# Deeper state-buffer rotation, smaller gate scratch, and retuned background scheduling in the fused adaLN, selective-scan and MoE kernel

A Trainium2 kernel in raw Bass, reviewed for correctness before it was run.

## The reference

~~~python
import numpy as np
import jax
import jax.numpy as jnp
def _softmax(x, axis=-1):
    return jax.nn.softmax(x, axis=axis)
def _gelu(x):
    return jax.nn.gelu(x, approximate=True)
def _silu(x):
    return jax.nn.silu(x)
def _sigmoid(x):
    return jax.nn.sigmoid(x)
def _layernorm(x, axis=-1, eps=1e-05):
    m = jnp.mean(x, axis=axis, keepdims=True)
    v = jnp.var(x, axis=axis, keepdims=True)
    return (x - m) / jnp.sqrt(v + eps)
def _scatter_add(tgt, idx, src, axis=0):
    return tgt.at[idx].add(src)
def _segment_sum(src, seg, n):
    return jax.ops.segment_sum(src, seg, n)
kernel_name = 'mk_adaln_d1_jaxref_r4_9f0040'
def setup_inputs(seed: int=0):
    np.random.seed(seed)
    _w = jnp.asarray
    def _L0_attn_setup():
        import jax, jax.numpy as jnp
        import numpy as np
        D_INNER = 256
        STATE = 16
        DT_RANK = 64
        def _combine(carry, nxt):
            a1, b1 = carry
            a2, b2 = nxt
            return (a1 * a2, a2 * b1 + b2)
        key = jax.random.key(seed)
        k_u, k_x, k_dt, k_b = jax.random.split(key, 4)
        u = jax.random.normal(k_u, (2, 512, D_INNER), dtype=jnp.float32)
        A_log = jnp.broadcast_to(jnp.log(jnp.arange(1, STATE + 1, dtype=jnp.float32))[None, :], (D_INNER, STATE))
        W_x = jax.random.normal(k_x, (DT_RANK + 2 * STATE, D_INNER), dtype=jnp.float32) * 0.02
        W_dt = jax.random.normal(k_dt, (D_INNER, DT_RANK), dtype=jnp.float32) * 0.02
        dt_init = jnp.exp(jax.random.uniform(k_b, (D_INNER,), dtype=jnp.float32) * (np.log(0.1) - np.log(0.001)) + np.log(0.001))
        b_dt = dt_init + jnp.log(-jnp.expm1(-dt_init))
        D_param = jnp.ones((D_INNER,), dtype=jnp.float32)
        return {'u': u, 'A_log': A_log, 'W_x': W_x, 'W_dt': W_dt, 'b_dt': b_dt, 'D_param': D_param}
    _L0_attn_in = _L0_attn_setup()
    def _L0_ffn_setup():
        import jax, jax.numpy as jnp
        import numpy as np
        TOP_K = 2
        key = jax.random.key(seed)
        k1, k2, k3 = jax.random.split(key, 3)
        B, S, H, E = (4, 512, 256, 8)
        hidden_states = jax.random.normal(k1, (B, S, H), dtype=jnp.float32)
        Wg = jax.random.normal(k2, (H, E), dtype=jnp.float32) * H ** (-0.5)
        We = jax.random.normal(k3, (E, H, H), dtype=jnp.float32) * H ** (-0.5)
        be = jnp.zeros((E, H), dtype=jnp.float32)
        return {'hidden_states': hidden_states, 'Wg': Wg, 'We': We, 'be': be}
    _L0_ffn_in = _L0_ffn_setup()
    _L0_c = _w((lambda *s: np.random.randn(*s).astype(np.float32) * 0.05)(8, 256))
    _L0_wmod = _w((lambda *s: np.random.randn(*s).astype(np.float32) * 0.05)(256, 6 * 256) * 256 ** (-0.5))
    _d = {'L0_attn_u': _L0_attn_in['u'], 'L0_attn_A_log': _L0_attn_in['A_log'], 'L0_attn_W_x': _L0_attn_in['W_x'], 'L0_attn_W_dt': _L0_attn_in['W_dt'], 'L0_attn_b_dt': _L0_attn_in['b_dt'], 'L0_attn_D_param': _L0_attn_in['D_param'], 'L0_ffn_Wg': _L0_ffn_in['Wg'], 'L0_ffn_We': _L0_ffn_in['We'], 'L0_ffn_be': _L0_ffn_in['be'], 'L0_c': _L0_c, 'L0_wmod': _L0_wmod}
    _x0 = _d['L0_attn_u']
    _d['L0_attn_u'] = jax.random.normal(jax.random.fold_in(jax.random.key(seed), 1), (8, 1024, 256), dtype=_x0.dtype)
    del _x0
    return _d
def reference(L0_attn_u, L0_attn_A_log, L0_attn_W_x, L0_attn_W_dt, L0_attn_b_dt, L0_attn_D_param, L0_ffn_Wg, L0_ffn_We, L0_ffn_be, L0_c, L0_wmod):
    def _L0_attn_ref(u, A_log, W_x, W_dt, b_dt, D_param):
        import jax, jax.numpy as jnp
        import numpy as np
        D_INNER = 256
        STATE = 16
        DT_RANK = 64
        def _combine(carry, nxt):
            a1, b1 = carry
            a2, b2 = nxt
            return (a1 * a2, a2 * b1 + b2)
        N = A_log.shape[1]
        dt_rank = W_dt.shape[1]
        x_dbl = jnp.einsum('bld,ed->ble', u, W_x)
        dt_raw = x_dbl[..., :dt_rank]
        B_sel = x_dbl[..., dt_rank:dt_rank + N]
        C_sel = x_dbl[..., dt_rank + N:]
        dt = jax.nn.softplus(jnp.einsum('blr,dr->bld', dt_raw, W_dt) + b_dt)
        A = -jnp.exp(A_log)
        A_bar = jnp.exp(dt[..., None] * A)
        dB_u = (dt * u)[..., None] * B_sel[:, :, None, :]
        _, h = jax.lax.associative_scan(_combine, (A_bar, dB_u), axis=1)
        y = jnp.einsum('bldn,bln->bld', h, C_sel)
        return y + u * D_param
    def _L0_ffn_ref(hidden_states, Wg, We, be):
        import jax, jax.numpy as jnp
        import numpy as np
        TOP_K = 2
        B, S, H = hidden_states.shape
        T = B * S
        x = hidden_states.reshape(T, H)
        probs = jax.nn.softmax(x @ Wg, axis=-1)
        top_vals, top_idx = jax.lax.top_k(probs, TOP_K)
        gates = top_vals / jnp.sum(top_vals, axis=-1, keepdims=True)
        expert_out = jnp.einsum('th,ehd->etd', x, We) + be[:, None, :]
        tok = jnp.arange(T)[:, None]
        sel = expert_out[top_idx, tok, :]
        out = jnp.sum(gates[..., None] * sel, axis=1)
        return out.reshape(B, S, H)
    x = L0_attn_u
    mod = (_silu(L0_c) @ L0_wmod).reshape(L0_c.shape[0], 6, 1, -1)
    sa, ca, ga, sb, cb, gb = (mod[:, 0], mod[:, 1], mod[:, 2], mod[:, 3], mod[:, 4], mod[:, 5])
    ga = (2 * (ga >= 0) - 1) * jnp.maximum(jnp.abs(ga), 0.25)
    gb = (2 * (gb >= 0) - 1) * jnp.maximum(jnp.abs(gb), 0.25)
    h = _layernorm(x, axis=-1) * (1 + ca) + sa
    x = x + ga * _L0_attn_ref(h, L0_attn_A_log, L0_attn_W_x, L0_attn_W_dt, L0_attn_b_dt, L0_attn_D_param)
    h = _layernorm(x, axis=-1) * (1 + cb) + sb
    x = x + gb * _L0_ffn_ref(h, L0_ffn_Wg, L0_ffn_We, L0_ffn_be)
    return x
_drawn_inputs = setup_inputs
def setup_inputs(seed=0):
    import zlib
    import numpy as np
    out = dict(_drawn_inputs(seed))
    spreads = {'L0_attn_D_param': (1.0, 0.2), 'L0_ffn_be': (0.0, 0.448)}
    factors = {'L0_attn_A_log': 8.0, 'L0_attn_W_x': 5.976, 'L0_attn_W_dt': 8.0, 'L0_attn_b_dt': 7.774}
    for name, (base, spread) in spreads.items():
        noise = np.random.default_rng([zlib.crc32(name.encode()), seed]).standard_normal(out[name].shape)
        drawn = base * np.exp(spread * noise) if base else spread * noise
        out[name] = jnp.asarray(drawn.astype(out[name].dtype))
    for name, factor in factors.items():
        out[name] = (out[name] * factor).astype(out[name].dtype)
    return out
~~~

## The kernel before

This version passed the check below.

~~~python
from contextlib import ExitStack
import concourse.bass as bass
from concourse import mybir
ALU = mybir.AluOpType
ACT = mybir.ActivationFunctionType
AX = mybir.AxisListType
F32 = mybir.dt.float32
F32R = mybir.dt.float32r
NB, L, D, N, R, E = 8, 1024, 256, 16, 64, 8
P, BLK, CH = 128, 8, 512
EPS = 1e-5
SEM_MAX = 1500
class Queue:
    def __init__(self, ctx, nc, name):
        self.ctx, self.nc, self.name = ctx, nc, name
        self.items, self.n, self.k, self.sem = [], SEM_MAX, 0, None
    def do(self, fn, *after):
        if self.n >= SEM_MAX:
            self.sem = self.ctx.enter_context(self.nc.semaphore(f"{self.name}{self.k}"))
            self.k, self.n = self.k + 1, 0
        self.n += 1
        self.items.append((fn, after, self.sem, 1))
        return (self.sem, self.n)
    def dma(self, dst, src, sem, count, *after):
        self.items.append((lambda e: e.dma_start(dst, src), after, sem, 16))
        return (sem, 16 * count)
    def issue(self, eng):
        seen = {}
        for fn, after, sem, by in self.items:
            for s, v in after:
                if seen.get(id(s), 0) < v:
                    eng.wait_ge(s, v)
                    seen[id(s)] = v
            if fn is not None:
                fn(eng).then_inc(sem, by)
def adaln_block(nc, x, A_log, WxT, WdtT, b_dt, D_par, Wg, We, be, cT, wmod, out):
    with ExitStack() as ctx:
        def sb(name, shape, dt=F32):
            return ctx.enter_context(nc.sbuf_tensor(name, shape, dt))
        def sem(name):
            return ctx.enter_context(nc.semaphore(name))
        pe, act, dve, pool, sp = (Queue(ctx, nc, q) for q in ("pe", "act", "dve", "pool", "sp"))
        ps = ctx.enter_context(nc.psum_tensor("ps", [P, 8, CH], F32))
        BR, Y, MB = (0, 1, 2), (3, 4), (5, 6, 7)
        X = sb("X", [P, 3, BLK, D])
        xh = sb("xh", [P, BLK, D])
        hT = sb("hT", [P, 2, 2, L])
        h2T = sb("h2T", [P, 2, L])
        dt = sb("dt", [P, 2, L])
        dtu = sb("dtu", [P, 2, L])
        rows = sb("rows", [R + E, L])
        dtr, gT = rows[0:R], rows[R:R + E]
        S = sb("S", [P, 2, L], F32R)
        Cr = sb("Cr", [P, N, L])
        av = sb("av", [P, 3, CH])
        h = sb("h", [P, 4, L])
        sp_t = sb("sp_t", [P, 3, CH])
        identf = sb("identf", [P, P])
        selE = sb("selE", [P, 2 * N])
        sel = sb("sel", [P, 2 * N], F32R)
        wx = sb("wx", [P, 2, P])
        wrow = sb("wrow", [R + E, D])
        wdt, beb = wrow[0:R], wrow[R:R + E]
        we = sb("we", [P, 2, E, D])
        wg = sb("wg", [P, 2, E])
        wm = Cr[:, 0:3].rearrange("p n l -> p (n l)").rearrange("p (k m) -> p k m", k=2)
        cc = sb("cc", [P, 4, 2, NB])
        An = sb("An", [P, 3, 2, N])
        bd = sb("bd", [P, 2])
        Dp = sb("Dp", [P, 2])
        md = sb("md", [P, 6, 2, NB])
        mt = sb("mt", [P, 2, 2, NB])
        Dga = sb("Dga", [P, 2, NB])
        gbw = sb("gbw", [NB, 3, D])
        gbr = sb("gbr", [P, D])
        dga = sb("dga", [P, 2, 2, P])
        st = sb("st", [P, 2, BLK, 6])
        mv = sb("mv", [P, 2, BLK, 2])
        rs = sb("rs", [P, 2, 3, BLK])
        mhalf = sb("mhalf", [P, BLK])
        ga_t = sb("ga_t", [P, 7, BLK, E])
        gs = sb("gs", [P, 10, BLK])
        iw = sb("iw", [P, BLK, E])
        acc = sb("acc", [P, 2, D])
        s_x = [sem(f"s_x{i}") for i in range(3)]
        s_o = [sem(f"s_o{i}") for i in range(3)]
        s_w = sem("s_w")
        nw = 0
        def loadw(dst, src):
            nonlocal nw
            nw += 1
            return sp.dma(dst, src, s_w, nw)
        def load_x(b, *after):
            return sp.dma(X[:, b % 3], x[b].rearrange("(k p) d -> p k d", p=P), s_x[b % 3], b // 3 + 1, *after)
        ev_x = {0: load_x(0)}
        loadw(cc[:, 0], cT.rearrange("(k p) b -> p k b", p=P))
        loadw(wm, wmod.rearrange("(k p) m -> p k m", p=P))
        loadw(An[:, 0], A_log.rearrange("(k p) n -> p k n", p=P))
        loadw(bd[:], b_dt)
        loadw(Dp[:], D_par)
        wxv = WxT.rearrange("(k p) e -> p k e", p=P)
        loadw(wx[:, :, 0:96], wxv)
        loadw(wx[:, :, 96:128], wxv[:, :, 64:96])
        loadw(wdt, WdtT)
        loadw(wg[:], Wg.rearrange("(k p) e -> p k e", p=P))
        loadw(beb, be)
        loadw(we[:, 0], We[:, 0:P].rearrange("e p d -> p e d"))
        ev_w = loadw(we[:, 1], We[:, P:2 * P].rearrange("e p d -> p e d"))
        ev_x[1] = load_x(1)
        e = pool.do(lambda g: g.memset(identf[:], 0.0))
        ev_id = pool.do(lambda g: g.affine_select(out=identf[:], in_=identf[:], compare_op=ALU.not_equal, fill=1.0,
                                                  base=0, pattern=[[-1, P]], channel_multiplier=1), e)
        e = pool.do(lambda g: g.memset(selE[:], 0.0))
        for off in (64, 96):
            e = pool.do(lambda g, off=off: g.affine_select(out=selE[:], in_=selE[:], compare_op=ALU.not_equal,
                                                           fill=1.0, base=-off, pattern=[[-1, 2 * N]],
                                                           channel_multiplier=1), e)
        ev_sel = act.do(lambda g: g.activation(sel[:], selE[:], ACT.Copy), e)
        pool.do(lambda g: g.memset(mhalf[:], -0.5))
        for k in range(E):
            ev_c = pool.do(lambda g, k=k: g.memset(iw[:, :, k:k + 1], float(E - k)))
        e = act.do(lambda g: g.activation(An[:, 1], An[:, 0], ACT.Exp), ev_w)
        ev_A = dve.do(lambda g: g.tensor_scalar(An[:, 2], An[:, 1], -1.0, None, ALU.mult), e)
        e = act.do(lambda g: g.activation(cc[:, 1], cc[:, 0], ACT.Exp, scale=-1.0), ev_w)
        e = dve.do(lambda g: g.tensor_scalar(cc[:, 2], cc[:, 1], 1.0, None, ALU.add), e)
        e = dve.do(lambda g: g.reciprocal(cc[:, 3], cc[:, 2]), e)
        e = dve.do(lambda g: g.tensor_tensor(cc[:, 1], cc[:, 0], cc[:, 3], ALU.mult), e)
        for m in range(12):
            for k in range(2):
                ev = pe.do(lambda g, m=m, k=k: g.matmul(ps[:, MB[0], m * NB:(m + 1) * NB], wm[:, k, m * P:(m + 1) * P],
                                                        cc[:, 1, k, :], start=(k == 0), stop=(k == 1)), ev_w, e)
        ev_cs = e
        mdf = md[:].rearrange("p j h b -> p (j h b)")
        e = dve.do(lambda g: g.tensor_copy(mdf, ps[:, MB[0], 0:96]), ev)
        m_free = [e, e, e]
        for j in (1, 4):
            e = dve.do(lambda g, j=j: g.tensor_scalar(md[:, j], md[:, j], 1.0, None, ALU.add), e)
        e = dve.do(lambda g: g.scalar_tensor_tensor(out=mt[:, 0], in0=md[:, 2], scalar=-1.0, in1=md[:, 2],
                                                    op0=ALU.mult, op1=ALU.max), e)
        e = dve.do(lambda g: g.tensor_scalar(mt[:, 1], mt[:, 0], 0.25, None, ALU.max), e)
        e = dve.do(lambda g: g.tensor_scalar(mt[:, 0], md[:, 2], 0.0, 2.0, ALU.is_ge, ALU.mult), e)
        e = dve.do(lambda g: g.scalar_tensor_tensor(out=md[:, 2], in0=mt[:, 0], scalar=-1.0, in1=mt[:, 1],
                                                    op0=ALU.add, op1=ALU.mult), e)
        ev_md = dve.do(lambda g: g.tensor_tensor(Dga[:], md[:, 2], Dp[:].unsqueeze(2).to_broadcast([P, 2, NB]),
                                                 ALU.mult), e)
        for k in range(2):
            ev_wm = e = pe.do(lambda g, k=k: g.matmul(ps[0:NB, MB[1], 0:D], cc[:, 1, k, :], wm[:, k, 5 * D:6 * D],
                                                      start=(k == 0), stop=(k == 1)), ev_cs)
        m_free[1] = e = dve.do(lambda g: g.tensor_copy(gbw[:, 2], ps[0:NB, MB[1], 0:D]), e)
        e = dve.do(lambda g: g.scalar_tensor_tensor(out=gbw[:, 0], in0=gbw[:, 2], scalar=-1.0, in1=gbw[:, 2],
                                                    op0=ALU.mult, op1=ALU.max), e)
        e = dve.do(lambda g: g.tensor_scalar(gbw[:, 1], gbw[:, 0], 0.25, None, ALU.max), e)
        e = dve.do(lambda g: g.tensor_scalar(gbw[:, 0], gbw[:, 2], 0.0, 2.0, ALU.is_ge, ALU.mult), e)
        ev_gb = dve.do(lambda g: g.scalar_tensor_tensor(out=gbw[:, 2], in0=gbw[:, 0], scalar=-1.0, in1=gbw[:, 1],
                                                        op0=ALU.add, op1=ALU.mult), e)
        m_next = 0
        def take_m():
            nonlocal m_next
            while m_free[m_next] is None:
                m_next = (m_next + 1) % 3
            s = m_next
            m_next = (m_next + 1) % 3
            fr = m_free[s]
            m_free[s] = None
            return s, MB[s], fr
        def get_m():
            while sum(f is not None for f in m_free) < 2:
                yield 1
            return take_m()
        held, now, UB = set(), 0, 2 * N * 2
        tails, stage = set(), {"tail": "head"}
        def hold(what):
            while what in held:
                yield 1
            held.add(what)
        ev_hT, ev_S, ev_dt, ev_dtu, ev_dga = {}, {}, {}, {}, {}
        free_S, free_dt, free_xh = {}, {}, None
        def norm(src_ready, which, b, src, dst, dst_free):
            nonlocal free_xh
            w = which
            for k in range(BLK):
                dve.do(lambda g, k=k: g.bn_stats(st[:, w, k], src[:, k]), src_ready[k])
                yield
            for k in range(BLK):
                e = dve.do(lambda g, k=k: g.bn_aggr(mv[:, w, k], st[:, w, k]), (dve.sem, dve.n))
            e = dve.do(lambda g: g.tensor_scalar(rs[:, w, 0], mv[:, w, :, 1], EPS, None, ALU.add), e)
            e = pool.do(lambda g: g.tensor_tensor(rs[:, w, 1], rs[:, w, 0], mhalf[:], ALU.pow), e, ev_c)
            yield 4
            e = dve.do(lambda g: g.scalar_tensor_tensor(out=rs[:, w, 2], in0=mv[:, w, :, 0], scalar=-1.0,
                                                        in1=rs[:, w, 1], op0=ALU.mult, op1=ALU.mult), e)
            yield from hold("xh")
            first = free_xh
            ex = []
            for k in range(BLK):
                ex.append(act.do(lambda g, k=k: g.activation(xh[:, k], src[:, k], ACT.Identity,
                                                             bias=rs[:, w, 2, k:k + 1], scale=rs[:, w, 1, k:k + 1]),
                                 e, *([first] if first else [])))
                yield
            evs = {}
            while which == 0 and b >= 2 and b - 2 not in free_hT:
                yield 1
            if which == 0 and b >= 2:
                dst_free = [free_hT[b - 2]]
            for c in range(2):
                for hf in range(2):
                    s, bank, fr = yield from get_m()
                    for q in range(4):
                        k = 4 * c + q
                        e = pe.do(lambda g, k=k, q=q, hf=hf, bank=bank: g.transpose(
                            ps[:, bank, q * P:(q + 1) * P], xh[:, k, hf * P:(hf + 1) * P], identf[:]), ex[k], fr, ev_id)
                    free_xh = e
                    yield 1
                    evs[hf, c] = m_free[s] = act.do(
                        lambda g, hf=hf, c=c, bank=bank: g.activation(
                            dst[:, hf, c * CH:(c + 1) * CH], ps[:, bank], ACT.Identity,
                            bias=md[:, 3 * w, hf, b:b + 1], scale=md[:, 3 * w + 1, hf, b:b + 1]),
                        e, ev_md, *dst_free)
                    yield
            held.discard("xh")
            yield 1
            return evs
        free_hT, free_dga, free_spt = {}, {}, None
        free_dtr, ev_dtr = {}, {}
        def prologue(b):
            w = b % 2
            if b >= 2:
                while b >= 3 and b - 3 not in tails:
                    yield 1
                ev_x[b] = load_x(b, *([out_done[b - 3]] if b >= 3 else []))
                yield 5
            xs = X[:, b % 3]
            evs = yield from norm([ev_x[b]] * BLK, 0, b, xs, hT[:, w], [])
            ev_hT[b] = evs
            ev_dga[b] = {}
            for hf in range(2):
                ev_dga[b][hf] = dve.do(lambda g, hf=hf: g.tensor_scalar(dga[:, w, hf], identf[:], md[:, 2, hf, b:b + 1],
                                                                        None, ALU.mult), ev_id, ev_md,
                                       *([free_dga[b - 2]] if b >= 2 else []))
            ev_S[b], ev_dtr[b] = {}, {}
            for c in range(2):
                cs = slice(c * CH, (c + 1) * CH)
                s, bank, fr = yield from get_m()
                for k in range(2):
                    e = pe.do(lambda g, k=k, cs=cs, bank=bank: g.matmul(ps[:, bank], wx[:, k], hT[:, w, k, cs],
                                                                        start=(k == 0), stop=(k == 1)),
                              evs[k, c], fr, ev_w)
                    yield
                er = ev_dtr[b][c] = act.do(lambda g, cs=cs, bank=bank: g.activation(dtr[:, cs], ps[0:R, bank], ACT.Copy),
                                           e, *([free_dtr[c]] if c in free_dtr else []))
                e = act.do(lambda g, cs=cs, bank=bank: g.activation(S[R:P, w, cs], ps[R:P, bank], ACT.Copy), e,
                           *([free_S[b - 2]] if b >= 2 else []))
                ev_S[b][c] = m_free[s] = dve.do(
                    lambda g, cs=cs, bank=bank: g.tensor_tensor(S[96:P, w, cs], ps[96:P, bank],
                                                                S[96:P, w, cs].bitcast(F32), ALU.subtract), e, er)
                yield
            ev_dt[b], ev_dtu[b] = {}, {}
            while now < (b - 1) * UB + UB // 2:
                yield 1
            yield from delta(b, 0)
        def delta(b, hf):
            nonlocal free_spt
            w = b % 2
            yield from hold("spt")
            for c in range(2):
                cs = slice(c * CH, (c + 1) * CH)
                s, bank, fr = yield from get_m()
                e = free_dtr[c] = pe.do(lambda g, bank=bank, cs=cs: g.matmul(
                    ps[:, bank], wdt[:, hf * P:(hf + 1) * P], dtr[:, cs], start=True, stop=True), ev_dtr[b][c], fr)
                yield 1
                w0 = [free_spt] if free_spt else []
                e = act.do(lambda g, bank=bank: g.activation(sp_t[:, 0], ps[:, bank], ACT.Abs, bias=bd[:, hf:hf + 1]),
                           e, *w0)
                er2 = act.do(lambda g, bank=bank, cs=cs: g.activation(dt[:, hf, cs], ps[:, bank], ACT.Relu,
                                                                      bias=bd[:, hf:hf + 1]),
                             *([free_dt[hf]] if hf in free_dt else []))
                m_free[s] = er2
                yield
                e = act.do(lambda g: g.activation(sp_t[:, 1], sp_t[:, 0], ACT.Exp, scale=-1.0), e)
                e2 = act.do(lambda g: g.activation(sp_t[:, 2], sp_t[:, 1], ACT.Ln, bias=1.0), e)
                e = act.do(lambda g: g.activation(sp_t[:, 0], sp_t[:, 1], ACT.Identity, bias=1.0), e2)
                yield 3
                e = dve.do(lambda g: g.scalar_tensor_tensor(out=sp_t[:, 2], in0=sp_t[:, 0], scalar=-1.0,
                                                            in1=sp_t[:, 2], op0=ALU.add, op1=ALU.subtract), e)
                e = dve.do(lambda g: g.scalar_tensor_tensor(out=sp_t[:, 1], in0=sp_t[:, 2], scalar=-1.0,
                                                            in1=sp_t[:, 1], op0=ALU.mult, op1=ALU.add), e)
                e = dve.do(lambda g, cs=cs: g.tensor_tensor(dt[:, hf, cs], sp_t[:, 1], dt[:, hf, cs], ALU.add), e, er2)
                free_spt = ev_dt[b][hf, c] = e
                ev_dtu[b][hf, c] = dve.do(lambda g, cs=cs: g.tensor_tensor(
                    dtu[:, hf, cs], dt[:, hf, cs], hT[:, w, hf, cs], ALU.mult), e, ev_hT[b][hf, c])
                yield
            held.discard("spt")
        ev_z = {}
        out_done = {}
        acc_free = {}
        free_h2T, free_gT = None, None
        def tail(b):
            nonlocal free_h2T, free_gT
            yield from hold("tail")
            stage["tail"] = "head"
            xs = X[:, b % 3]
            ex2 = []
            for k in range(0, BLK, 2):
                s, bank, fr = yield from get_m()
                for q in range(2):
                    for hf in range(2):
                        e = pe.do(lambda g, k=k, q=q, hf=hf, bank=bank: g.transpose(
                            ps[:, bank, q * D + hf * P:q * D + (hf + 1) * P],
                            hT[:, b % 2, hf, (k + q) * P:(k + q + 1) * P], identf[:]), fr, ev_z[b][hf, k // 4])
                if k == BLK - 2:
                    free_hT[b] = e
                yield 1
                e = m_free[s] = dve.do(lambda g, k=k, bank=bank: g.tensor_tensor(
                    xs[:, k:k + 2].rearrange("p k d -> p (k d)"), ps[:, bank],
                    xs[:, k:k + 2].rearrange("p k d -> p (k d)"), ALU.add), e)
                ex2 += [e, e]
                yield
            evs = yield from norm(ex2, 1, b, xs, h2T, [free_h2T] if free_h2T else [])
            s, bank, fr = yield from get_m()
            for k in range(BLK):
                for hf in range(2):
                    e = pe.do(lambda g, k=k, hf=hf, bank=bank: g.matmul(
                        ps[:, bank, k * E:(k + 1) * E], h2T[:, hf, k * P:(k + 1) * P], wg[:, hf],
                        start=(hf == 0), stop=(hf == 1)), evs[hf, k // 4], fr)
                yield
            yield 1
            lg = ps[:, bank, 0:BLK * E].rearrange("p (k e) -> p k e", e=E)
            T = [ga_t[:, i] for i in range(7)]
            V = [gs[:, i] for i in range(10)]
            def bc(i):
                return V[i].unsqueeze(2).to_broadcast([P, BLK, E])
            def top1(e, src, j, w1, w2, oh):
                e = dve.do(lambda g: g.tensor_reduce(V[j], T[src], AX.X, ALU.max), e)
                e = dve.do(lambda g: g.tensor_tensor(T[w1], T[src], bc(j), ALU.is_equal), e)
                e = dve.do(lambda g: g.tensor_tensor(T[w2], T[w1], iw[:], ALU.mult), e, ev_c)
                e = dve.do(lambda g: g.tensor_reduce(V[j + 1], T[w2], AX.X, ALU.max), e)
                return dve.do(lambda g: g.tensor_tensor(T[oh], T[w2], bc(j + 1), ALU.is_equal), e)
            e = dve.do(lambda g: g.tensor_reduce(V[0], lg, AX.X, ALU.max), e)
            e = dve.do(lambda g: g.tensor_tensor(T[0], lg, bc(0), ALU.subtract), e)
            m_free[s] = e
            e = act.do(lambda g: g.activation(T[1], T[0], ACT.Exp), e)
            yield 2
            e = dve.do(lambda g: g.tensor_reduce(V[1], T[1], AX.X, ALU.add), e)
            e = dve.do(lambda g: g.reciprocal(V[2], V[1]), e)
            e = dve.do(lambda g: g.tensor_tensor(T[0], T[1], bc(2), ALU.mult), e)
            e = top1(e, 0, 3, 1, 2, 3)
            yield
            e = dve.do(lambda g: g.scalar_tensor_tensor(out=T[4], in0=T[3], scalar=-2.0, in1=T[0], op0=ALU.mult,
                                                        op1=ALU.add), e)
            e = top1(e, 4, 5, 1, 2, 5)
            yield
            e = dve.do(lambda g: g.tensor_tensor(T[1], T[3], T[5], ALU.add), e)
            e = dve.do(lambda g: g.tensor_tensor(V[7], V[3], V[5], ALU.add), e)
            e = dve.do(lambda g: g.reciprocal(V[8], V[7]), e)
            e = dve.do(lambda g: g.tensor_tensor(T[2], T[1], T[0], ALU.mult), e)
            eg = dve.do(lambda g: g.tensor_tensor(T[6], T[2], bc(8), ALU.mult), e, *([acc_free["g"]] if "g" in acc_free else []))
            G = T[6]
            egT = []
            for c in range(2):
                yield 2
                s, bank, fr = yield from get_m()
                for q in range(4):
                    k = 4 * c + q
                    e = pe.do(lambda g, k=k, q=q, bank=bank: g.transpose(ps[0:E, bank, q * P:(q + 1) * P], G[:, k],
                                                                         identf[:]), eg, fr)
                yield 1
                e = m_free[s] = act.do(lambda g, c=c, bank=bank: g.activation(
                    gT[:, c * CH:(c + 1) * CH], ps[0:E, bank], ACT.Copy), e, *([free_gT] if free_gT else []))
                egT.append(e)
            s, bank, fr = yield from get_m()
            e = pe.do(lambda g, bank=bank: g.matmul(ps[:, bank, 0:D], identf[0:NB, b:b + 1].to_broadcast([NB, P]),
                                                    gbw[:, 2], start=True, stop=True), ev_gb, fr)
            egb = m_free[s] = act.do(lambda g, bank=bank: g.activation(gbr[:], ps[:, bank, 0:D], ACT.Copy), e,
                                     *([acc_free["g"]] if "g" in acc_free else []))
            prev = egb
            def gate(k, q, s, bank, ready):
                nonlocal prev
                a = acc[:, k % 2]
                if q == 4:
                    e = m_free[s] = dve.do(lambda g: g.tensor_tensor(a, ps[:, bank, 0:D], a, ALU.add), ready, prev)
                    e = dve.do(lambda g: g.tensor_tensor(a, a, gbr[:], ALU.mult), e, egb)
                    e = dve.do(lambda g: g.tensor_tensor(xs[:, k], xs[:, k], a, ALU.add), e)
                    acc_free["g"] = e
                    if k % 4 == 3:
                        k0 = k - 3
                        out_done[b] = sp.dma(out[b, k0 * P:(k0 + 4) * P].rearrange("(k p) d -> p k d", p=P),
                                             xs[:, k0:k0 + 4], s_o[b % 3], 2 * (b // 3) + k // 4 + 1, e)
                    return
                for r in range(2):
                    ex = 2 * q + r
                    if ex == 0:
                        prev = dve.do(lambda g: g.tensor_scalar(a, ps[:, bank, 0:D], G[:, k, 0:1], None, ALU.mult),
                                      ready, eg)
                    else:
                        prev = dve.do(lambda g, r=r, ex=ex: g.scalar_tensor_tensor(
                            out=a, in0=ps[:, bank, r * D:(r + 1) * D], scalar=G[:, k, ex:ex + 1], in1=a,
                            op0=ALU.mult, op1=ALU.add), ready, prev)
                m_free[s] = prev
            stage["tail"] = "ffn"
            pending = None
            for k in range(BLK):
                for q in range(5):
                    s, bank, fr = yield from get_m()
                    if q < 4:
                        for hf in range(2):
                            e = pe.do(lambda g, k=k, q=q, hf=hf, bank=bank: g.matmul(
                                ps[:, bank], h2T[:, hf, k * P:(k + 1) * P],
                                we[:, hf, 2 * q:2 * q + 2].rearrange("p e d -> p (e d)"), start=(hf == 0),
                                stop=(hf == 1)), fr)
                            if hf == 0:
                                if pending:
                                    gate(*pending)
                                pending = None
                                yield
                        free_h2T = e
                    else:
                        e = pe.do(lambda g, k=k, bank=bank: g.matmul(ps[:, bank, 0:D], gT[:, k * P:(k + 1) * P], beb,
                                                                     start=True, stop=True), egT[k // 4], fr)
                        free_gT = e
                        gate(*pending)
                    pending = (k, q, s, bank, e)
                    yield
            yield
            gate(*pending)
            tails.add(b)
            held.discard("tail")
        br_free, a_free, h_free, cr_free, y_free = {}, {}, {}, {}, {}
        ev_br, ev_cr, ev_a, ev_bm, ev_h = {}, {}, {}, {}, {}
        def unit(i):
            b, r = divmod(i, UB)
            return b, r // (2 * N), r // 2 % N, r % 2
        def feed(i):
            b, hf, n, c = unit(i)
            cs, bk = slice(c * CH, (c + 1) * CH), BR[i % 3]
            ev_br[i] = pe.do(lambda g: g.matmul(ps[:, bk], sel[R:P, n:n + 1].to_broadcast([R, P]), S[R:P, b % 2, cs],
                                                start=True, stop=True),
                             ev_S[b][c], ev_sel, *([br_free[bk]] if bk in br_free else []))
            free_S[b] = ev_br[i]
            if hf == 0:
                s, bank, fr = take_m()
                e = pe.do(lambda g: g.matmul(ps[:, bank], sel[R:P, N + n:N + n + 1].to_broadcast([R, P]),
                                             S[R:P, b % 2, cs], start=True, stop=True), fr)
            ev_a[i] = act.do(lambda g: g.activation(av[:, i % 3], dt[:, hf, cs], ACT.Exp,
                                                    scale=An[:, 2, hf, n:n + 1]),
                             ev_dt[b][hf, c], ev_A, *([a_free[i % 3]] if i % 3 in a_free else []))
            free_dt[hf] = ev_a[i]
            if hf == 0:
                ev_cr[n, c] = m_free[s] = act.do(lambda g: g.activation(Cr[:, n, cs], ps[:, bank], ACT.Copy), e,
                                                 ev_wm, *([cr_free[n]] if n in cr_free else []))
        def times_b(i):
            b, hf, n, c = unit(i)
            cs, bk = slice(c * CH, (c + 1) * CH), BR[i % 3]
            ev_bm[i] = dve.do(lambda g: g.tensor_tensor(ps[:, bk], ps[:, bk], dtu[:, hf, cs], ALU.mult), ev_br[i],
                              ev_dtu[b][hf, c])
        def scan(i):
            b, hf, n, c = unit(i)
            cs, bk, slot = slice(c * CH, (c + 1) * CH), BR[i % 3], i // 2 % 4
            init = 0.0 if c == 0 else h[:, slot, CH - 1:CH]
            e = ev_h[i] = dve.do(lambda g: g.tensor_tensor_scan(h[:, slot, cs], av[:, i % 3], ps[:, bk], init,
                                                                ALU.mult, ALU.add), ev_bm[i], ev_a[i],
                                 *([h_free[slot]] if slot in h_free else []), *([ev_h[i - 1]] if c else []))
            br_free[bk] = a_free[i % 3] = e
        ev_sum = {}
        def times_c(i):
            b, hf, n, c = unit(i)
            slot, even = i // 2 % 4, (i // 2 - 1) % 4
            e = pool.do(lambda g: g.tensor_tensor(h[:, slot], h[:, slot], Cr[:, n], ALU.mult), ev_h[i],
                        ev_cr[n, 0], ev_cr[n, 1])
            if hf == 1:
                cr_free[n] = e
            if n % 2:
                ev_sum[i] = h_free[slot] = pool.do(lambda g: g.tensor_tensor(h[:, even], h[:, even], h[:, slot],
                                                                             ALU.add), e)
        def sums(i):
            b, hf, n, c = unit(i)
            w, even = b % 2, (i // 2 - 1) % 4
            for c in range(2):
                e = pe.do(lambda g, c=c: g.matmul(ps[:, Y[c]], dga[:, w, hf], h[:, even, c * CH:(c + 1) * CH],
                                                  start=(n == 1), stop=(n == N - 1)), ev_sum[i], ev_dga[b][hf],
                          *([y_free[c]] if c in y_free else []))
            h_free[even] = free_dga[b] = e
            if n == N - 1:
                return lambda: gated(b, hf, e)
        def gated(b, hf, e):
            for c in range(2):
                z = hT[:, b % 2, hf, c * CH:(c + 1) * CH]
                ev_z.setdefault(b, {})[hf, c] = y_free[c] = dve.do(lambda g, c=c, z=z: g.scalar_tensor_tensor(
                    out=z, in0=z, scalar=Dga[:, hf, b:b + 1], in1=ps[:, Y[c]], op0=ALU.mult, op1=ALU.add), e)
        work = []
        def background(i, quota, credit):
            while True:
                ready = [x for x in work if x[1] <= i and (
                    credit >= 1 if x[2] == "tail" and stage["tail"] == "ffn" else quota >= 1)]
                if not ready:
                    return credit
                x = ready[0]
                if x[2] == "tail" and stage["tail"] == "ffn" and x is first_tail():
                    credit -= 1
                else:
                    quota -= 1
                try:
                    x[1] = i + (next(x[0]) or 0)
                except StopIteration:
                    work.remove(x)
        def first_tail():
            return [x for x in work if x[2] == "tail"][0]
        def finish(pick=None):
            while work and (pick is None or pick in [x[2] for x in work]):
                for x in work:
                    x[1] = 0
                background(0, 8, 2)
            for x in work:
                x[1] = 0
        for _ in prologue(0):
            pass
        for _ in delta(0, 1):
            pass
        total = NB * UB
        late = {}
        feed(0)
        feed(1)
        times_b(0)
        QUOTA, RATE, credit = 3, 1.5, 0.0
        for i in range(total):
            b, hf, n, c = unit(i)
            now = i
            if i % UB == 0:
                if b >= 1:
                    work.append([delta(b, 1), i, "delta"])
                if b + 1 < NB:
                    work.append([prologue(b + 1), i + 4, "prologue"])
            if i % UB == 2 and b >= 1:
                work.append([tail(b - 1), i + 3, "tail"])
            if i % UB == UB // 2 - 3:
                finish("delta")
            if i % UB == UB - 3 and b + 1 < NB:
                finish("prologue")
            if i + 2 < total:
                feed(i + 2)
            if i + 1 < total:
                times_b(i + 1)
            scan(i)
            if c == 1:
                times_c(i)
                if n % 2:
                    late.setdefault(i + 4, []).append(lambda i=i: sums(i))
            for fn in late.pop(i, []):
                f = fn()
                if f:
                    late.setdefault(i + 1, []).append(f)
            credit = background(i, QUOTA, min(credit + RATE, 4))
        for k in sorted(late):
            for fn in late[k]:
                f = fn()
                if f:
                    f()
        finish()
        for _ in tail(NB - 1):
            pass
        for b in range(NB - 3, NB):
            sp.items.append((None, (out_done[b],), None, 0))
        block = ctx.enter_context(nc.Block())
        @block.sync
        def _(eng):
            sp.issue(eng)
        @block.gpsimd
        def _(eng):
            pool.issue(eng)
        @block.scalar
        def _(eng):
            eng.preload_act_table_set("natural_log_exp_and_others")
            act.issue(eng)
        @block.vector
        def _(eng):
            dve.issue(eng)
        @block.tensor
        def _(eng):
            pe.issue(eng)
def kernel(**inputs):
    import numpy as _np
    import concourse.bacc as _bacc
    from concourse import mybir as _mybir
    from concourse.bass_utils import run_bass_kernel_spmd as _run
    a = {k: _np.asarray(v) for k, v in inputs.items()}
    ins = {
        "x": a["L0_attn_u"],
        "A_log": a["L0_attn_A_log"],
        "WxT": a["L0_attn_W_x"].T,
        "WdtT": a["L0_attn_W_dt"].T,
        "b_dt": a["L0_attn_b_dt"].reshape(2, 128).T,
        "D_par": a["L0_attn_D_param"].reshape(2, 128).T,
        "Wg": a["L0_ffn_Wg"],
        "We": a["L0_ffn_We"],
        "be": a["L0_ffn_be"],
        "cT": a["L0_c"].T,
        "wmod": a["L0_wmod"],
    }
    nc = _bacc.Bacc("TRN2", target_bir_lowering=False, num_devices=1)
    arrays, args = {}, []
    for name, v in ins.items():
        v = _np.ascontiguousarray(v)
        arrays[f"in_{name}"] = v
        args.append(nc.dram_tensor(f"in_{name}", v.shape, _mybir.dt.from_np(v.dtype), kind="ExternalInput").ap())
    out = nc.dram_tensor("out_0", (NB, L, D), _mybir.dt.float32, kind="ExternalOutput").ap()
    adaln_block(nc, *args, out)
    r = _run(nc, [arrays], core_ids=[0])
    return r.results[0]["out_0"]
~~~

## The change

The change gives the scan output `h` a fifth slot, so that VectorE can run further ahead of the GpSimd multiply and the TensorE sum. The slot counts become the constants `HS` and `AS`. To make room, `gbw` shrinks to one row set and borrows `acc` as scratch during setup. The second half of the first delta moves into the background work, and the tail and prologue start points, quota and credit rate are retuned for better overlap.

~~~diff
--- before.py
+++ after.py
@@ -6,9 +6,9 @@
 AX = mybir.AxisListType
 F32 = mybir.dt.float32
 F32R = mybir.dt.float32r
 NB, L, D, N, R, E = 8, 1024, 256, 16, 64, 8
-P, BLK, CH = 128, 8, 512
+P, BLK, CH, HS, AS = 128, 8, 512, 5, 3
 EPS = 1e-5
 SEM_MAX = 1500
 class Queue:
     def __init__(self, ctx, nc, name):
@@ -51,10 +51,10 @@
         rows = sb("rows", [R + E, L])
         dtr, gT = rows[0:R], rows[R:R + E]
         S = sb("S", [P, 2, L], F32R)
         Cr = sb("Cr", [P, N, L])
-        av = sb("av", [P, 3, CH])
-        h = sb("h", [P, 4, L])
+        av = sb("av", [P, AS, CH])
+        h = sb("h", [P, HS, L])
         sp_t = sb("sp_t", [P, 3, CH])
         identf = sb("identf", [P, P])
         selE = sb("selE", [P, 2 * N])
         sel = sb("sel", [P, 2 * N], F32R)
@@ -70,9 +70,9 @@
         Dp = sb("Dp", [P, 2])
         md = sb("md", [P, 6, 2, NB])
         mt = sb("mt", [P, 2, 2, NB])
         Dga = sb("Dga", [P, 2, NB])
-        gbw = sb("gbw", [NB, 3, D])
+        gbw = sb("gbw", [NB, D])
         gbr = sb("gbr", [P, D])
         dga = sb("dga", [P, 2, 2, P])
         st = sb("st", [P, 2, BLK, 6])
         mv = sb("mv", [P, 2, BLK, 2])
@@ -145,14 +145,14 @@
                                                  ALU.mult), e)
         for k in range(2):
             ev_wm = e = pe.do(lambda g, k=k: g.matmul(ps[0:NB, MB[1], 0:D], cc[:, 1, k, :], wm[:, k, 5 * D:6 * D],
                                                       start=(k == 0), stop=(k == 1)), ev_cs)
-        m_free[1] = e = dve.do(lambda g: g.tensor_copy(gbw[:, 2], ps[0:NB, MB[1], 0:D]), e)
-        e = dve.do(lambda g: g.scalar_tensor_tensor(out=gbw[:, 0], in0=gbw[:, 2], scalar=-1.0, in1=gbw[:, 2],
+        m_free[1] = e = dve.do(lambda g: g.tensor_copy(gbw[:], ps[0:NB, MB[1], 0:D]), e)
+        e = dve.do(lambda g: g.scalar_tensor_tensor(out=acc[0:NB, 0], in0=gbw[:], scalar=-1.0, in1=gbw[:],
                                                     op0=ALU.mult, op1=ALU.max), e)
-        e = dve.do(lambda g: g.tensor_scalar(gbw[:, 1], gbw[:, 0], 0.25, None, ALU.max), e)
-        e = dve.do(lambda g: g.tensor_scalar(gbw[:, 0], gbw[:, 2], 0.0, 2.0, ALU.is_ge, ALU.mult), e)
-        ev_gb = dve.do(lambda g: g.scalar_tensor_tensor(out=gbw[:, 2], in0=gbw[:, 0], scalar=-1.0, in1=gbw[:, 1],
+        e = dve.do(lambda g: g.tensor_scalar(acc[0:NB, 1], acc[0:NB, 0], 0.25, None, ALU.max), e)
+        e = dve.do(lambda g: g.tensor_scalar(acc[0:NB, 0], gbw[:], 0.0, 2.0, ALU.is_ge, ALU.mult), e)
+        ev_gb = dve.do(lambda g: g.scalar_tensor_tensor(out=gbw[:], in0=acc[0:NB, 0], scalar=-1.0, in1=acc[0:NB, 1],
                                                         op0=ALU.add, op1=ALU.mult), e)
         m_next = 0
         def take_m():
             nonlocal m_next
@@ -367,9 +367,9 @@
                     gT[:, c * CH:(c + 1) * CH], ps[0:E, bank], ACT.Copy), e, *([free_gT] if free_gT else []))
                 egT.append(e)
             s, bank, fr = yield from get_m()
             e = pe.do(lambda g, bank=bank: g.matmul(ps[:, bank, 0:D], identf[0:NB, b:b + 1].to_broadcast([NB, P]),
-                                                    gbw[:, 2], start=True, stop=True), ev_gb, fr)
+                                                    gbw[:], start=True, stop=True), ev_gb, fr)
             egb = m_free[s] = act.do(lambda g, bank=bank: g.activation(gbr[:], ps[:, bank, 0:D], ACT.Copy), e,
                                      *([acc_free["g"]] if "g" in acc_free else []))
             prev = egb
             def gate(k, q, s, bank, ready):
@@ -438,11 +438,11 @@
             if hf == 0:
                 s, bank, fr = take_m()
                 e = pe.do(lambda g: g.matmul(ps[:, bank], sel[R:P, N + n:N + n + 1].to_broadcast([R, P]),
                                              S[R:P, b % 2, cs], start=True, stop=True), fr)
-            ev_a[i] = act.do(lambda g: g.activation(av[:, i % 3], dt[:, hf, cs], ACT.Exp,
+            ev_a[i] = act.do(lambda g: g.activation(av[:, i % AS], dt[:, hf, cs], ACT.Exp,
                                                     scale=An[:, 2, hf, n:n + 1]),
-                             ev_dt[b][hf, c], ev_A, *([a_free[i % 3]] if i % 3 in a_free else []))
+                             ev_dt[b][hf, c], ev_A, *([a_free[i % AS]] if i % AS in a_free else []))
             free_dt[hf] = ev_a[i]
             if hf == 0:
                 ev_cr[n, c] = m_free[s] = act.do(lambda g: g.activation(Cr[:, n, cs], ps[:, bank], ACT.Copy), e,
                                                  ev_wm, *([cr_free[n]] if n in cr_free else []))
@@ -452,18 +452,18 @@
             ev_bm[i] = dve.do(lambda g: g.tensor_tensor(ps[:, bk], ps[:, bk], dtu[:, hf, cs], ALU.mult), ev_br[i],
                               ev_dtu[b][hf, c])
         def scan(i):
             b, hf, n, c = unit(i)
-            cs, bk, slot = slice(c * CH, (c + 1) * CH), BR[i % 3], i // 2 % 4
+            cs, bk, slot = slice(c * CH, (c + 1) * CH), BR[i % 3], i // 2 % HS
             init = 0.0 if c == 0 else h[:, slot, CH - 1:CH]
-            e = ev_h[i] = dve.do(lambda g: g.tensor_tensor_scan(h[:, slot, cs], av[:, i % 3], ps[:, bk], init,
+            e = ev_h[i] = dve.do(lambda g: g.tensor_tensor_scan(h[:, slot, cs], av[:, i % AS], ps[:, bk], init,
                                                                 ALU.mult, ALU.add), ev_bm[i], ev_a[i],
                                  *([h_free[slot]] if slot in h_free else []), *([ev_h[i - 1]] if c else []))
-            br_free[bk] = a_free[i % 3] = e
+            br_free[bk] = a_free[i % AS] = e
         ev_sum = {}
         def times_c(i):
             b, hf, n, c = unit(i)
-            slot, even = i // 2 % 4, (i // 2 - 1) % 4
+            slot, even = i // 2 % HS, (i // 2 - 1) % HS
             e = pool.do(lambda g: g.tensor_tensor(h[:, slot], h[:, slot], Cr[:, n], ALU.mult), ev_h[i],
                         ev_cr[n, 0], ev_cr[n, 1])
             if hf == 1:
                 cr_free[n] = e
@@ -471,9 +471,9 @@
                 ev_sum[i] = h_free[slot] = pool.do(lambda g: g.tensor_tensor(h[:, even], h[:, even], h[:, slot],
                                                                              ALU.add), e)
         def sums(i):
             b, hf, n, c = unit(i)
-            w, even = b % 2, (i // 2 - 1) % 4
+            w, even = b % 2, (i // 2 - 1) % HS
             for c in range(2):
                 e = pe.do(lambda g, c=c: g.matmul(ps[:, Y[c]], dga[:, w, hf], h[:, even, c * CH:(c + 1) * CH],
                                                   start=(n == 1), stop=(n == N - 1)), ev_sum[i], ev_dga[b][hf],
                           *([y_free[c]] if c in y_free else []))
@@ -511,26 +511,23 @@
             for x in work:
                 x[1] = 0
         for _ in prologue(0):
             pass
-        for _ in delta(0, 1):
-            pass
         total = NB * UB
         late = {}
         feed(0)
         feed(1)
         times_b(0)
-        QUOTA, RATE, credit = 3, 1.5, 0.0
+        QUOTA, RATE, PRO, credit = 5, 1.75, 10, 0.0
         for i in range(total):
             b, hf, n, c = unit(i)
             now = i
             if i % UB == 0:
-                if b >= 1:
-                    work.append([delta(b, 1), i, "delta"])
-                if b + 1 < NB:
-                    work.append([prologue(b + 1), i + 4, "prologue"])
-            if i % UB == 2 and b >= 1:
-                work.append([tail(b - 1), i + 3, "tail"])
+                work.append([delta(b, 1), i, "delta"])
+            if i % UB == 4 and b >= 1:
+                work.append([tail(b - 1), i, "tail"])
+            if i % UB == PRO and b + 1 < NB:
+                work.append([prologue(b + 1), i, "prologue"])
             if i % UB == UB // 2 - 3:
                 finish("delta")
             if i % UB == UB - 3 and b + 1 < NB:
                 finish("prologue")
~~~

## The check

The check is the build for the chip, then a run in the instruction-level simulator with its race detector on. The run must end, and the outputs must be finite and agree with the reference within bounds. The ways it can end:

A. it passes
B. a data race: two accesses to the same memory (SBUF, PSUM or DRAM) that nothing orders, a PSUM bank conflict among them
C. a semaphore race: a wait that different increments can meet, or an increment or clear that is not ordered with a wait and can change what the wait sees
D. deadlock or hang: instructions wait on each other for ever, whether the build finds the cycle, the simulator stops, or the run times out
E. NaN or inf turns up in an output or on the way
F. wrong values: finite, but they differ from the reference by more than the check allows
G. a read of memory that was never written or still holds another tile's data, or an access out of bounds
H. the build refuses the kernel: no space, an operand or instruction that the hardware rules do not allow, or a check of the builder such as low-precision accumulation
I. the chip stops the program with an error

## The review, before the run

**SBUF space (least trusted).** The change adds one slot of `h`: 1024 × 4 = 4096 bytes per partition. It removes two rows of `gbw`: 2 × 256 × 4 = 2048 bytes. Net growth is 2048 bytes in a kernel that already aliases `wm` onto `Cr` and packs `rows` and `wrow`.

Bytes per partition after the change:
- X 24576, xh 8192, hT 16384, h2T 8192, dt 8192, dtu 8192, rows 4096, S 8192: 86016.
- Cr 65536, av 6144, h 20480, sp_t 6144: running total 184320.
- identf 512, selE and sel 256, wx 1024, wrow 1024, we 16384, wg 64: 203584.
- cc 256, An 384, bd and Dp 16, md 384, mt 128, Dga 64: 204816.
- gbw 1024, gbr 1024, dga 2048: 208912.
- st 384, mv 128, rs 192, mhalf 32, ga_t 1792, gs 320, iw 256: 212016.
- acc 2048: 214064.

The Trainium skill's "SBUF — State Buffer" page gives 224 KiB active per partition, less 16 KiB of DMA-descriptor scratch. That leaves about 208 KiB, or 212992 bytes. The earlier version summed to 212016 and fitted with 976 bytes to spare. The new sum is 1072 bytes over. A tensor on 8 partitions saves nothing, since its bytes are reserved on all 128. All tensors stay open in one `ExitStack`, so nothing is returned. In declaration order, `acc = sb("acc", [P, 2, D])` is the allocation that no longer fits.

**`h` rotation.** Let m = i // 2. An even m is released by `sums` at trip 2m+7. Its slot is written again by the scan of pair m+5 at trip 2m+10. An odd m is released in `times_c` at trip 2m+1. `scan`, `times_c` and `sums` all use `% HS`, and `h_free[slot]` is always refreshed before reuse. Safe.

**`av`.** `AS` is 3, the old value, and every index uses it. Safe.

**`acc` as setup scratch.** All uses are on VectorE, and each step waits on the previous `e`. The first `bn_aggr` waits on `(dve.sem, dve.n)`, which covers `ev_gb`; the gate's first write to `acc` comes later through `eg`. The matmul reading `gbw[:]` waits on `ev_gb`. Shapes are [8, 256] throughout. Safe.

**`delta(0, 1)` in background.** It is queued at trip 0. `finish("delta")` at trip 29 forces it before `feed(32)` at trip 30 and `times_b(32)` at trip 31. It reads `dtr` around trips 0 to 5. `prologue(1)` starts at trip 10 and rewrites `dtr` only after its norm, behind `free_dtr[c]`. `sp_t` is guarded by `hold("spt")` and `free_spt`. Safe.

**Tail at offset 4.** The last `sums` of a block runs at offset 3 and its `gated` at offset 4. The late list is popped before `background` in the same trip, so `ev_z` exists when the tail first reads it.

**Prologue at offset 10.** `free_dga`, `free_S` and `free_hT` are set earlier or waited for. `prologue(b+1)` may hold `xh` while waiting for `free_hT[b-1]`, but the tail sets that before it wants `xh`. `b - 3 not in tails` keeps an older tail out of that cycle.

**PSUM banks.** `get_m` takes a bank only when two are free, so `take_m` in `feed` always finds one. BR and Y guards are unchanged.

**Semaphores and hangs.** Every compute wait names an instruction emitted earlier, so the in-order queues cannot form a cycle. Instruction counts do not change. `SEM_MAX` rotation points may shift slightly, which is a small risk.

**Numerics.** The arithmetic and accumulation order per element are unchanged.

Only the allocation remains open. The doubt is whether the builder's real limit is a little above 208 KiB.

Chances: A 22%, B 4%, C 1%, D 2%, E 1%, F 2%, G 1%, H 66%, I 1%.

Forecast: H

## The result

The version was refused by the build.

~~~text
AssertionError: ran out of SBUF while allocating tensor acc (dt.float32[128, 2, 256]); need 2048B, have 768B (base=228576, top=229344)
  line 601, in kernel: adaln_block(nc, *args, out)
  line 84, in adaln_block: acc = sb("acc", [P, 2, D])
  line 39, in sb: return ctx.enter_context(nc.sbuf_tensor(name, shape, dt))
~~~

## The repair

A later version passed the same check. Against the failing version:

~~~diff
--- before.py
+++ after.py
@@ -74,14 +74,14 @@
         gbw = sb("gbw", [NB, D])
         gbr = sb("gbr", [P, D])
         dga = sb("dga", [P, 2, 2, P])
-        st = sb("st", [P, 2, BLK, 6])
+        st = sb("st", [P, BLK, 6])
         mv = sb("mv", [P, 2, BLK, 2])
         rs = sb("rs", [P, 2, 3, BLK])
         mhalf = sb("mhalf", [P, BLK])
-        ga_t = sb("ga_t", [P, 7, BLK, E])
+        ga_t = sb("ga_t", [P, 6, BLK, E])
         gs = sb("gs", [P, 10, BLK])
         iw = sb("iw", [P, BLK, E])
-        acc = sb("acc", [P, 2, D])
+        acc = sb("acc", [P, D])
         s_x = [sem(f"s_x{i}") for i in range(3)]
         s_o = [sem(f"s_o{i}") for i in range(3)]
         s_w = sem("s_w")
@@ -147,11 +147,11 @@
             ev_wm = e = pe.do(lambda g, k=k: g.matmul(ps[0:NB, MB[1], 0:D], cc[:, 1, k, :], wm[:, k, 5 * D:6 * D],
                                                       start=(k == 0), stop=(k == 1)), ev_cs)
         m_free[1] = e = dve.do(lambda g: g.tensor_copy(gbw[:], ps[0:NB, MB[1], 0:D]), e)
-        e = dve.do(lambda g: g.scalar_tensor_tensor(out=acc[0:NB, 0], in0=gbw[:], scalar=-1.0, in1=gbw[:],
+        e = dve.do(lambda g: g.scalar_tensor_tensor(out=acc[0:NB], in0=gbw[:], scalar=-1.0, in1=gbw[:],
                                                     op0=ALU.mult, op1=ALU.max), e)
-        e = dve.do(lambda g: g.tensor_scalar(acc[0:NB, 1], acc[0:NB, 0], 0.25, None, ALU.max), e)
-        e = dve.do(lambda g: g.tensor_scalar(acc[0:NB, 0], gbw[:], 0.0, 2.0, ALU.is_ge, ALU.mult), e)
-        ev_gb = dve.do(lambda g: g.scalar_tensor_tensor(out=gbw[:], in0=acc[0:NB, 0], scalar=-1.0, in1=acc[0:NB, 1],
+        e = dve.do(lambda g: g.tensor_scalar(gbr[0:NB], acc[0:NB], 0.25, None, ALU.max), e)
+        e = dve.do(lambda g: g.tensor_scalar(acc[0:NB], gbw[:], 0.0, 2.0, ALU.is_ge, ALU.mult), e)
+        ev_gb = dve.do(lambda g: g.scalar_tensor_tensor(out=gbw[:], in0=acc[0:NB], scalar=-1.0, in1=gbr[0:NB],
                                                         op0=ALU.add, op1=ALU.mult), e)
         m_next = 0
         def take_m():
@@ -179,10 +179,10 @@
             nonlocal free_xh
             w = which
             for k in range(BLK):
-                dve.do(lambda g, k=k: g.bn_stats(st[:, w, k], src[:, k]), src_ready[k])
+                dve.do(lambda g, k=k: g.bn_stats(st[:, k], src[:, k]), src_ready[k])
                 yield
             for k in range(BLK):
-                e = dve.do(lambda g, k=k: g.bn_aggr(mv[:, w, k], st[:, w, k]), (dve.sem, dve.n))
+                e = dve.do(lambda g, k=k: g.bn_aggr(mv[:, w, k], st[:, k]), (dve.sem, dve.n))
             e = dve.do(lambda g: g.tensor_scalar(rs[:, w, 0], mv[:, w, :, 1], EPS, None, ALU.add), e)
             e = pool.do(lambda g: g.tensor_tensor(rs[:, w, 1], rs[:, w, 0], mhalf[:], ALU.pow), e, ev_c)
             yield 4
@@ -324,7 +324,7 @@
                 yield
             yield 1
             lg = ps[:, bank, 0:BLK * E].rearrange("p (k e) -> p k e", e=E)
-            T = [ga_t[:, i] for i in range(7)]
+            T = [ga_t[:, i] for i in range(6)]
             V = [gs[:, i] for i in range(10)]
             def bc(i):
                 return V[i].unsqueeze(2).to_broadcast([P, BLK, E])
@@ -352,8 +352,8 @@
             e = dve.do(lambda g: g.tensor_tensor(V[7], V[3], V[5], ALU.add), e)
             e = dve.do(lambda g: g.reciprocal(V[8], V[7]), e)
             e = dve.do(lambda g: g.tensor_tensor(T[2], T[1], T[0], ALU.mult), e)
-            eg = dve.do(lambda g: g.tensor_tensor(T[6], T[2], bc(8), ALU.mult), e, *([acc_free["g"]] if "g" in acc_free else []))
-            G = T[6]
+            eg = dve.do(lambda g: g.tensor_tensor(T[4], T[2], bc(8), ALU.mult), e, *([acc_free["g"]] if "g" in acc_free else []))
+            G = T[4]
             egT = []
             for c in range(2):
                 yield 2
@@ -374,12 +374,12 @@
             prev = egb
             def gate(k, q, s, bank, ready):
                 nonlocal prev
-                a = acc[:, k % 2]
+                a = acc[:]
                 if q == 4:
                     e = m_free[s] = dve.do(lambda g: g.tensor_tensor(a, ps[:, bank, 0:D], a, ALU.add), ready, prev)
                     e = dve.do(lambda g: g.tensor_tensor(a, a, gbr[:], ALU.mult), e, egb)
                     e = dve.do(lambda g: g.tensor_tensor(xs[:, k], xs[:, k], a, ALU.add), e)
-                    acc_free["g"] = e
+                    acc_free["g"] = prev = e
                     if k % 4 == 3:
                         k0 = k - 3
                         out_done[b] = sp.dma(out[b, k0 * P:(k0 + 4) * P].rearrange("(k p) d -> p k d", p=P),
@@ -389,7 +389,7 @@
                     ex = 2 * q + r
                     if ex == 0:
                         prev = dve.do(lambda g: g.tensor_scalar(a, ps[:, bank, 0:D], G[:, k, 0:1], None, ALU.mult),
-                                      ready, eg)
+                                      ready, eg, prev)
                     else:
                         prev = dve.do(lambda g, r=r, ex=ex: g.scalar_tensor_tensor(
                             out=a, in0=ps[:, bank, r * D:(r + 1) * D], scalar=G[:, k, ex:ex + 1], in1=a,
~~~

## Which parts matter

Each of these was run through the same check:

- only the part of the repair at lines 81 to 154 (from `ga_t = sb("ga_t", [P, 7, BLK, E])`) of the failing version: was refused by the build ("IndexError: index 6 for dimension 1 is out of range [0, 6) for [128, 6, 8, 8]. Note bass does not support negative indexing. /   line 601, in kernel: adaln_block(nc, *args, out) /   line 547, in adaln_block: credit = background(i, QUOTA, min(credit + RATE, 4))")
- the repair without its part at lines 77 to 77 (from `st = sb("st", [P, 2, BLK, 6])`) of the failing version: was refused by the build ("AssertionError: bn_stats output free size must be 6, got 48 /   line 569, in adaln_block: @block.vector /   line 571, in _: dve.issue(eng)")
- the repair without its part at lines 182 to 185 (from `dve.do(lambda g, k=k: g.bn_stats(st[:, w, k], src[:, k]), src_ready[k]`) of the failing version: was refused by the build ("AssertionError: bn_stats output free size must be 6, got 1 /   line 569, in adaln_block: @block.vector /   line 571, in _: dve.issue(eng)")
- the repair without its part at lines 327 to 356 (from `T = [ga_t[:, i] for i in range(7)]`) of the failing version: was refused by the build ("IndexError: index 6 for dimension 1 is out of range [0, 6) for [128, 6, 8, 8]. Note bass does not support negative indexing. /   line 601, in kernel: adaln_block(nc, *args, out) /   line 547, in adaln_block: credit = background(i, QUOTA, min(credit + RATE, 4))")
- the repair without its part at lines 377 to 377 (from `a = acc[:, k % 2]`) of the failing version: was refused by the build ("AssertionError: tensor_scalar free size mismatch: AP[0] has 1 elements per partition, AP[1] has 256 elements per partition /   line 569, in adaln_block: @block.vector /   line 571, in _: dve.issue(eng)")
- the repair without its part at lines 382 to 392 (from `acc_free["g"] = e`) of the failing version: failed with a data race ("RaceCondition: Single-core race (core 0) / WRITE(acc) without proper synchronization with prior op READ(acc) which is DVE instruction #372, but this WRITE is only synchronized with DVE instructions through #371. / Prior Instruction I-4321 : DVE TensorTensor wait:S[dve0]>=371 out=[dt.float32@X_set:[[6144, 128], [1, 256]]] in=[dt.float32@X_set:[[6144, 128], [1, 256]], dt.float32@acc_set:[[256, 128], [1, 256]]] op=AluOpType.add  update:S[dve0]++1")

## Why

**The fault.** `h = sb("h", [P, HS, L])` with `HS` equal to 5 adds one slot of 1024 × 4 = 4096 bytes per partition. `gbw = sb("gbw", [NB, D])` gives back two rows of 256 × 4 = 1024 bytes, which is 2048 bytes. It has only 8 partitions, but its bytes count on every partition. The other declarations keep their size, since `AS` is 3 as before. The kernel therefore grows by 2048 bytes.

**The arithmetic of the message.** At `acc = sb("acc", [P, 2, D])` the allocator stands at 228576 with a top of 229344. That leaves 768 bytes, and `acc` needs 2 × 256 × 4 = 2048. The shortfall is 1280 bytes. Counting back, the earlier version reached `acc` at 228576 − 2048 = 226528 and ended at 228576, with 768 bytes to spare. A growth of 2048 bytes could not fit into 768. `acc` is named because it is the first allocation that does not fit, here the last tensor declared; it did not grow.

The top is 32 bytes below 224 KiB. The declared tensors ahead of `acc` sum to 212016 bytes, so the base holds another 16560. Of this, 16384 matches the 16 KiB descriptor scratch. Nothing shown explains the remaining 176 bytes or the 32 at the top.

**What removes it.** Two declarations clear the allocation:
- `ga_t` goes from seven slots to six, which saves 256 bytes.
- `acc = sb("acc", [P, D])` saves 1024 bytes.

Together they save 1280 bytes, exactly the shortfall: 228320 + 1024 = 229344. The runs agree. The part at lines 81 to 154 alone gets past line 84 and fails later on index 6 of `ga_t`. The repair without its line 77 also gets past it and fails in `dve.issue(eng)` on the shape of `st`. The smaller `st` therefore only adds 192 bytes of slack. Keeping the old `st` together with its old `bn_stats` and `bn_aggr` lines should fit with nothing left (not run).

This is a cure, since the memory demand really falls; no check is silenced.

**What follows from the smaller buffers.**
- `T` is cut to six entries and the gates move to `G = T[4]`. Without this the build stops on index 6.
- `a = acc[:]` replaces the index on `k % 2`. Without it the `tensor_scalar` shapes differ.
- `acc_free["g"] = prev = e` and the added `prev` in the wait of the `ex == 0` write are needed because consecutive `k` now share one buffer. Without them, the detector reports a write of `acc` ordered only through instruction #371, while #372, an add that reads it, is left unordered. This race belongs to the single buffer; it is not what the build refused.
- The setup lines that use `acc[0:NB]` and `gbr[0:NB]` replace the second half of `acc`.

**Unrelated.** The `% HS` and `% AS` indices, the queued `delta(b, 1)`, the start offsets and the values of `QUOTA`, `RATE` and `PRO` are untouched by the repair, and that version passes.

**Not settled.** Going back to `HS` equal to 4 in the failing version should also get past this allocation, with 2816 bytes left (not run). The other effects of the change in the failing version itself were never simulated, because it never built.

## On a chip

The build refuses the kernel, so nothing reaches a chip. The room ends 32 bytes below a physical limit, though part of what fills it appears to be a reserve: the declared tensors alone, 214064 bytes, are below 229376. The Trainium skill's "SBUF — State Buffer" page puts 224 KiB of active memory in each partition, with an unbacked address hole above it. If the printed base is the partition offset, `acc` would end at 230624, which is 1248 bytes past 229376; what an access there would do is not shown.

## The review in hindsight

The review was right, and the deciding step was adding up every declaration in order rather than only the difference: "The new sum is 1072 bytes over." It also counted the 8-partition `gbw` at its full bytes per partition, and named `acc` as "the allocation that no longer fits". The build stopped on exactly that line.

One real flaw is small. The sum left out 208 bytes that the declarations do not show, so the review gave the earlier version "976 bytes to spare", where the tool's numbers imply 768, and an overrun of 1072 where it was 1280. The doubt "whether the builder's real limit is a little above 208 KiB" could not be closed from the code. The tool shows the room to be slightly less than the review assumed: 176 more bytes were in use and the top was 32 lower.

## What to carry to other kernels

When a change adds a slot to a buffer, add up all the on-chip allocations per partition against the real limit, and count a tensor on few partitions at its full row size. Compare the net growth with the spare room of the version that last built, and leave a few hundred bytes for overhead that the declarations do not show. The tensor named in an out-of-memory message is the one being allocated when the room ran out, not necessarily the one that grew. When a double buffer is cut to one to win space, add the wait from the last reader to the next first write unless something already orders the two: here, for `acc`, the run without it was a data race.
